# A change to a kernel

A Trainium2 kernel in raw Bass for eight cores. Each change is traced through the code before it is run; then its result is given, and at the end why.

## The inputs

From the reference program:

~~~python
kernel_name = 'mk_seq_preln_d2_jaxref_1024_3ebe4b'
~~~

The reference program's inputs, by name, type and shape, before any split over the cores:

~~~text
L0_attn_x: float32 [8, 2048, 1024]
L0_attn_norm_scale: float32 [1024]
L0_attn_w_in: float32 [1024, 4256]
L0_attn_conv_weight: float32 [4, 2048]
L0_attn_conv_bias: float32 [2048]
L0_attn_A_log: float32 [32]
L0_attn_dt_bias: float32 [32]
L0_attn_w_out: float32 [2048, 1024]
L0_ffn_W1: float32 [4096, 1024]
L0_ffn_b1: float32 [4096]
L0_ffn_W2: float32 [1024, 4096]
L0_ffn_b2: float32 [1024]
L1_attn_Wq: float32 [1024, 1024]
L1_attn_Wk: float32 [1024, 1024]
L1_attn_Wv: float32 [1024, 1024]
L1_attn_Wg: float32 [1024, 1024]
L1_attn_bg: float32 [1024]
L1_attn_Wo: float32 [1024, 1024]
L1_ffn_w_gate: int32 [3072, 1024]
L1_ffn_w_up: int32 [3072, 1024]
L1_ffn_w_down: int32 [1024, 3072]
~~~

## The kernel

This version passes the check below. Parts that the changes do not touch are left out, as marked.

~~~python
from contextlib import ExitStack
import numpy as np
import concourse.bass as bass
import concourse.mybir as mybir
from concourse.bass_utils import run_bass_kernel_spmd
from concourse.alu_op_type import AluOpType as ALU
F32 = mybir.dt.float32
BF16 = mybir.dt.bfloat16
I32 = mybir.dt.int32
AF = mybir.ActivationFunctionType
AX = mybir.AxisListType
D = 1024
T = 2048
DI = 2048
NH = 32
KC = 8
TILE = 512
PHASES = "ABCD"
class Scope:
    def __init__(self, nc, main, prefix):
        self.nc, self.main, self.prefix = nc, main, prefix
        self.stack = ExitStack()
    def sb(self, name, shape, dtype):
        return self.stack.enter_context(self.nc.sbuf_tensor(self.prefix + name, shape, dtype))
    def ps(self, name, shape, dtype):
        return self.stack.enter_context(self.nc.psum_tensor(self.prefix + name, shape, dtype))
    def sems(self, names):
        return {n: self.main.enter_context(self.nc.semaphore(self.prefix + n)) for n in names.split()}
    def close(self):
        self.stack.close()
def phase_A(nc, main, G):
    ntiles = T // TILE
    NQ = 4
    NG = 6
    NS = 8
    NU = 50
    P = Scope(nc, main, "pA_")
    xr, sid, sidb = G["xr"], G["sid"], G["sidb"]
# ... lines 39 to 46 left out
    late = ext("A_late", [128, TILE])
    lrow = ext("A_lrow", [8, TILE])
# ... lines 49 to 55 stand in the diff
    sbm = [P.sb(f"sbm{i}", [128, TILE + 4], BF16) for i in range(4)]
    halo = P.sb("halo", [128, 64], BF16)
# ... lines 58 to 64 stand in the diff
    stateb = [P.sb(f"stateb{i}", [128, DI], BF16) for i in range(2)]
    ring = [P.sb(f"ring{i}", [128, 1024], BF16) for i in range(NS)]
# ... lines 67 to 91 left out
    U = Scope(nc, main, "pAu_")
# ... lines 93 to 95 left out
    U = Scope(nc, main, "pAv_")
    xq = [U.sb(f"xq{i}", [128, TILE], BF16) for i in range(4)]
    t1 = [U.sb(f"t1_{i}", [128, TILE], F32) for i in range(2)]
    rms, var = t1
    U.close()
    eps = G["eps"]
    onesD = G["onesD"]
    U = Scope(nc, main, "pAp_")
    bank = [U.ps(f"bank{i}", [128, 512], F32) for i in range(8)]
    U.close()
    U = Scope(nc, main, "pAq_")
    bankb = [U.ps(f"bankb{i}", [128, 1024], BF16) for i in range(8)]
    U.close()
    stat = bank[6:8]
    expb = (bank[0], bank[5])
    gate_first = (3, 4, 5, 0, 2, 3)
    S = P.sems("d_ini d_late d_x0 d_x0b d_x1 d_x2 d_x3 d_c0 d_c1 d_c2 d_c3 d_c4 d_c5 d_w0 d_w1 d_w2 d_w3 d_w4 d_w5 d_w6 d_w7 "
               "d_L v_sel v_ini a_eA v_eA a_xq p_st a_ln v_ln v_xn g_res "
               "p_pj a_pj a_cx v_cv a_cv a_dt v_dt p_ms v_ms a_bt p_gt a_gt p_hT v_X v_X2 p_sU v_st a_sb g_dec "
               "d_s0 d_s1 a_ws p_E a_E v_M p_y a_y g_CE v_yg p_w p_o v_o")
    G["ring"] = [S["d_w%d" % k] for k in range(NS)], 16 * NU * ntiles // NS
    def load_piece(e, k):
        if k >= 2:
            e.wait_ge(S["a_ws"], k - 1)
        e.dma_start(ws[k % 2][:], G["B_piece"](k)).then_inc(S["d_s%d" % (k % 2)], 16)
    AFTER_SCAN = {38: 10, 40: 11, 44: 12, 46: 13, 48: 14, 49: 15}
    def x_tile(i, c):
        return xr[:, c * T + i * TILE:c * T + (i + 1) * TILE]
    CASTS = (0, 2, 6, 10, 18, 34)
    def nth_E(m):
# ... lines 126 to 133 stand in the diff
            return S["p_pj"], 18 * i + u + 1
        if u < 34:
            return S["p_gt"], 16 * i + u - 17
# ... lines 137 to 139 left out
    def sp(e):
        xv = xr[:].rearrange("p (c t) -> p c t", c=KC)
        xi = G["x_in"].rearrange("(c p) t -> p c t", p=128)
        e.dma_start(xv[:, 0:4, 0:TILE], xi[:, 0:4, 0:TILE]).then_inc(S["d_x0"], 16)
        e.dma_start(xv[:, 4:8, 0:TILE], xi[:, 4:8, 0:TILE]).then_inc(S["d_x0b"], 16)
        for i in range(ntiles):
            for u in range(NU):
# ... lines 147 to 169 left out
                if n >= NS:
                    e.wait_ge(*unit_used(n - NS))
                e.dma_start(ring[n % NS][:], wt[u]).then_inc(S["d_w%d" % (n % NS)], 16)
    def norm_sums(e, i, j):
# ... lines 174 to 180 stand in the diff
        if i > 0:
            e.wait_ge(S["g_res"], 24 * i)
            e.wait_ge(S["v_xn"], 16 * i)
        e.activation(mean[:], stat[0][:, 0:TILE], AF.Copy).then_inc(S["a_ln"], 1)
        e.wait_ge(S["a_ln"], b + 1)
        e.activation(rms[:], mean[:], AF.Square).then_inc(S["a_ln"], 1)
        e.wait_ge(S["v_ln"], 4 * i + 1)
        e.activation(rstd[:], var[:], AF.Ln, bias=eps[:, 0:1]).then_inc(S["a_ln"], 1)
        e.wait_ge(S["a_ln"], b + 3)
        e.activation(rstd[:], rstd[:], AF.Exp, scale=-0.5).then_inc(S["a_ln"], 1)
        e.wait_ge(S["v_ln"], 4 * i + 3)
# ... lines 192 to 197 stand in the diff
                     accum_out=G["acc"][:, k:k + 1]).then_inc(S["a_ws"], 1)
    def conv_silu(e, i, c):
# ... lines 200 to 204 left out
    def gate_silu(e, i, j):
        n = 16 * i + j
        r = gate_first[j] if j < NG else (j - NG) % 6
        e.wait_ge(S["p_gt"], n + 1)
        if n >= NG:
            e.wait_ge(S["v_yg"], n - NG + 1)
        e.activation(sg[n % NG][:], bank[r][:, 0:TILE], AF.Silu).then_inc(S["a_gt"], 1)
    def exp_L(e, i, p):
# ... lines 213 to 216 left out
        e.activation(eb[n % 2][:], expb[nth_eL(p) % 2][:, 0:TILE], AF.Exp, scale=-1.0).then_inc(S["a_E"], 1)
    def y_out(e, i, b):
        q, k = divmod(b, 4)
        e.wait_ge(S["p_y"], 32 * i + 2 * b + 2)
        dst = hb[:].rearrange("p (j t) -> p j t", j=16)[:, 4 * k:4 * k + 4, q * 128:(q + 1) * 128]
        e.activation(dst, bank[2 + b % 2][:, 0:TILE].rearrange("p (j t) -> p j t", j=4),
                     AF.Copy).then_inc(S["a_y"], 1)
    def state_cast(e, i, q):
        n = 4 * i + q
        e.wait_ge(S["v_st"], 2 * n + 2)
        if n >= 1:
            e.wait_ge(S["p_y"], 8 * n)
        dst = stateb[(n + 1) % 2][:].rearrange("p (j f c) -> p j f c", j=16, f=2)
# ... lines 230 to 233 left out
    def act(e):
# ... lines 235 to 250 left out
        for i in range(ntiles):
# ... lines 252 to 267 left out
            for c in range(16):
# ... lines 269 to 276 left out
                e.activation(cvt[n % 2][:], src[:, 0:TILE], AF.Identity, scale=scw[:, 4 * c + 3:4 * c + 4],
                             bias=scb[:, c:c + 1]).then_inc(S["a_pj"], 1)
                if c == 1:
# ... lines 280 to 283 left out
                    e.activation(Lst[0:32, :], R2[:], AF.Copy, scale=-1.0).then_inc(S["a_dt"], 1)
                    e.activation(R1[:], R2[:], AF.Exp).then_inc(S["a_dt"], 1)
                if c == 2:
                    e.wait_ge(S["v_dt"], 10 * i + 9)
                    e.activation(R3[:], R3[:], AF.Exp).then_inc(S["a_dt"], 1)
# ... lines 289 to 294 left out
            e.activation(BT[:], bankb[2][:, 0:256], AF.Copy).then_inc(S["a_bt"], 1)
            for j in range(NG):
# ... lines 297 to 299 left out
            for m in range(32):
# ... lines 301 to 303 left out
                e.activation(Ef[m % 4][:], expb[nth_E(m) % 2][:, 0:TILE], AF.Exp).then_inc(S["a_E"], 1)
# ... lines 305 to 309 left out
                    state_cast(e, i, m // 8)
                if m % 3 == 0 and m > 0:
# ... lines 312 to 327 stand in the diff
        e.wait_ge(S["a_ln"], 6 * i + 2)
        e.tensor_tensor(var[:], stat[1][:, 0:TILE], rms[:], ALU.subtract).then_inc(S["v_ln"], 1)
        e.wait_ge(S["a_ln"], 6 * i + 4)
        e.tensor_tensor(rms[:], rstd[:], rstd[:], ALU.mult).then_inc(S["v_ln"], 1)
        e.wait_ge(S["v_ln"], b + 2)
        e.tensor_tensor(var[:], rms[:], var[:], ALU.mult).then_inc(S["v_ln"], 1)
        e.wait_ge(S["a_ln"], 6 * i + 6)
        e.tensor_tensor(stat[1][:, 0:TILE], rstd[:], var[:], ALU.mult).then_inc(S["v_ln"], 1)
        if i > 0:
            e.wait_ge(S["p_gt"], 16 * i)
    def norm_chunk(e, i, c):
        n = 16 * i + 2 * c
        e.tensor_tensor(t1[c % 2][:], x_tile(i, c), stat[0][:, 0:TILE], ALU.subtract).then_inc(S["v_xn"], 1)
        if c == 0:
            e.wait_ge(S["v_ln"], 4 * i + 4)
# ... lines 343 to 353 stand in the diff
        e.wait_ge(S["a_dt"], 7 * i + 2)
        e.tensor_scalar(R0[:], R0[:], sdtb[:, 0:1], 0.0, ALU.add, ALU.max).then_inc(S["v_dt"], 1)
        e.wait_ge(S["a_dt"], 7 * i + 4)
        e.wait_ge(S["v_dt"], b + 1)
        e.tensor_tensor(R0[:], R0[:], R1[:], ALU.add).then_inc(S["v_dt"], 1)
        e.wait_ge(S["v_dt"], b + 2)
        e.tensor_scalar(R1[:], R0[:], negA[:, 0:1], None, ALU.mult, ALU.bypass).then_inc(S["v_dt"], 1)
        e.wait_ge(S["v_dt"], b + 3)
        for q in range(NQ):
            e.tensor_tensor_scan(R2[:, q * 128:(q + 1) * 128], ones32[:], R1[:, q * 128:(q + 1) * 128],
                                 zero32[:, 0:1], ALU.mult, ALU.add).then_inc(S["v_dt"], 1)
    def dt_second(e, i):
        e.wait_ge(S["a_dt"], 7 * i + 5)
        e.wait_ge(S["v_dt"], 10 * i + 7)
        e.scalar_tensor_tensor(Lst[32:64, :], R2[:], -1.0, Lst[0:32, :], ALU.mult,
                               ALU.subtract).then_inc(S["v_dt"], 1)
        L4 = R2[:].rearrange("p (q t) -> p q t", q=NQ)
        e.tensor_tensor(R3[:].rearrange("p (q t) -> p q t", q=NQ), L4[:, :, 127:128].broadcast_to([NH, NQ, 128]),
                        L4, ALU.subtract).then_inc(S["v_dt"], 1)
        e.wait_ge(S["a_dt"], 7 * i + 6)
        e4 = R1[:].rearrange("p (q t) -> p q t", q=NQ)
        e.tensor_tensor(eLd[:].rearrange("p (q j) -> p q j", q=NQ), bcast(spick[:], [NH, NQ, 16], 1),
                        e4[:, :, 127:128].broadcast_to([NH, NQ, 16]), ALU.mult).then_inc(S["v_dt"], 1)
# ... lines 377 to 407 left out
    def dve(e):
# ... lines 409 to 429 left out
        for i in range(ntiles):
# ... lines 431 to 446 left out
            for m in range(32):
# ... lines 448 to 452 left out
                e.tensor_tensor(Mb[m % 4][:].rearrange("p (h t) -> p h t", h=4),
                                Ef[m % 4][:].rearrange("p (h t) -> p h t", h=4),
                                bcast(bank[1][:, q * 128:(q + 1) * 128], [128, 4, 128], 1),
                                ALU.mult).then_inc(S["v_M"], 1)
                if g == 1:
                    e.wait_ge(S["p_sU"], n + 1)
                    e.wait_ge(S["g_dec"], n + 1)
                    for b in range(2):
                        e.tensor_tensor(state[:, 512 * b:512 * b + 512], state[:, 512 * b:512 * b + 512],
                                        bank[6 + b][:, 0:512], ALU.add).then_inc(S["v_st"], 1)
# ... lines 463 to 467 left out
            for j in range(16):
                e.wait_ge(S["a_gt"], 16 * i + j + 1)
                hj = hb[:, j * TILE:(j + 1) * TILE]
                e.tensor_tensor(hj, hj, sg[(16 * i + j) % NG][:], ALU.mult).then_inc(S["v_yg"], 1)
            if i + 1 < ntiles:
                norm_dve(e, i + 1)
                for c in range(KC):
# ... lines 475 to 481 stand in the diff
        e.wait_ge(S["d_x0b"], 16)
        e.dma_start(wt[2:6], W[2:6]).then_inc(S["d_c1"], 16)
# ... lines 484 to 487 left out
        for i in range(ntiles):
            for c in range(KC):
                b = 24 * i + 3 * c
                tmp = ptmp[c % 2]
                if c == 0:
                    e.wait_ge(S["a_ln"], 6 * i + 4)
                e.tensor_tensor(tmp[:], x_tile(i, c), mean[:], ALU.subtract).then_inc(S["g_res"], 1)
                e.wait_ge(S["g_res"], b + 1)
                e.tensor_tensor(tmp[:], tmp[:], rstd[:], ALU.mult).then_inc(S["g_res"], 1)
                e.wait_ge(S["g_res"], b + 2)
                e.wait_ge(S["v_xn"], 16 * i + 2 * c + 1)
                e.tensor_tensor(x_tile(i, c), x_tile(i, c), tmp[:], ALU.add).then_inc(S["g_res"], 1)
# ... lines 500 to 504 left out
            for pc in range(16):
# ... lines 506 to 508 left out
                if pc % 4 == 2:
                    e.wait_ge(S["v_ms"], 2 * i + 1)
                    if n >= 1:
                        e.wait_ge(S["v_st"], 2 * n)
# ... lines 513 to 523 left out
    def norm_pe(e, i, j):
        e.wait_ge(S["a_xq"], 16 * i + j + 1)
        e.matmul(stat[j % 2][:, 0:TILE], onesD[:], xq[(16 * i + j) % 4][:], start=(j < 2),
                 stop=(j >= 14)).then_inc(S["p_st"], 1)
# ... lines 528 to 562 left out
    def pe(e):
# ... lines 564 to 567 left out
        for i in range(ntiles):
# ... lines 569 to 610 left out
            for m in range(32):
# ... lines 612 to 635 left out
                for k in range(2):
                    j = 2 * g + k
                    col = ((m % 2) * 2 + k) * 128
                    dst = bank[2 + (m // 2) % 2][:, col:col + 128]
# ... lines 640 to 644 left out
                    op = e.matmul(dst, stateb[n % 2][:, j * 128:(j + 1) * 128],
# ... lines 646 to 654 left out
            for j in range(NG, 16):
                r = j - NG
# ... lines 657 to 662 left out
                elif r == 4:
                    e.wait_ge(S["v_X2"], 8 * (i + 1))
# ... lines 665 to 682 stand in the diff
                    for f in range(8):
# ... lines 684 to 703 stand in the diff
        if half == 0 and i > 0:
            e.wait_ge(S["v_xn"], 16 * i)
        for c in range(KC):
            e.wait_ge(S["a_xq"], 16 * i + 2 * c + half + 1)
            op = e.matmul(L["stat"][half][:, 0:TILE], L["onesD"][:],
                          L["xq"][:, (2 * c + half) * TILE:(2 * c + half + 1) * TILE],
                          start=(c == 0), stop=(c == KC - 1))
        op.then_inc(S["p_st"], 1)
def norm_act(e, S, i, L):
    e.wait_ge(S["p_st"], 2 * i + 1)
    if i > 0:
        e.wait_ge(S["v_var"], i)
    e.activation(L["m2"][:], L["stat"][0][:, 0:TILE], AF.Square).then_inc(S["a_m2"], 1)
    e.wait_ge(S["v_var"], i + 1)
    if i > 0:
        e.wait_ge(S["v_xn"], 16 * i)
# ... lines 720 to 733 stand in the diff
            e.wait_ge(S["a_rs"], 2 * i + 2)
            if free is not None:
                e.wait_ge(*free)
        e.wait_ge(S["v_xn"], n + 1)
        e.tensor_tensor(xn[:, c * TILE:(c + 1) * TILE], L["t1"][c % 2][:], L["rstd"][:],
                        ALU.mult).then_inc(S["v_xn"], 1)
def phase_B(nc, main, G, before):
    ntiles = T // TILE
    FF = 4096
    NFC = FF // 128
    NS = 8
    NW = 6
    LEAD = 6
    P = Scope(nc, main, "pB_")
    xr = G["xr"]
# ... lines 749 to 756 stand in the diff
    wsg = [P.sb(f"wsg{i}", [128, 1024], BF16) for i in range(3)]
    tot = P.sb("tot", [128, 2], F32)
# ... lines 759 to 763 left out
    L["stat"] = [P.ps(f"stat{i}", [128, 512], F32) for i in range(2)]
    S = P.sems("d_ini d_s0 d_s1 d_s2 d_s3 d_s4 d_s5 d_t0 d_t1 d_t2 d_t3 d_t4 d_t5 d_t6 d_t7 "
               "v_ini v_sc p_sc a_sg v_tn a_xq p_st a_m2 v_var a_rs v_xn p_h a_h p_o v_o")
    d_w, w0 = G["ring"]
    def place(r):
        return ("up", "down")[r // 8 % 2], r // 16, r % 8
    def piece(m):
        kind, h, k = place(m // 2)
        unit = 8 * h + k if kind == "up" else 16 + 2 * k + h
        return G["B_piece"](2 * unit + m % 2)
# ... lines 774 to 782 left out
    def load_unit(e, n):
        e.wait_ge(*unit_used(n - NS))
        e.wait_ge(S["d_t%d" % (n % NS)], 64)
        e.dma_start(ring[n % NS][:], wt[n % 32]).then_inc(d_w[n % NS], 16)
    def store_unit(e, n):
        e.wait_ge(S["v_tn"], 2 * n + 2)
        e.dma_start(wt[n], ring[n % NS][:]).then_inc(S["d_t%d" % (n % NS)], 16)
    def bank_free(e, g):
        if g >= 6:
# ... lines 792 to 794 left out
            else:
                e.wait_ge(S["v_o"], 16 * b + r - 32 + 1)
    def sp(e):
# ... lines 798 to 811 left out
    def signs(e, n):
        for m in (2 * n, 2 * n + 1):
            e.wait_ge(S["d_s%d" % (m % NW)], 16 * (m // NW + 1))
# ... lines 815 to 829 stand in the diff
            signs(e, n)
        for p in range(2):
            for r in range(32):
# ... lines 833 to 835 left out
                if kind == "up":
                    for g in range(4 * k, 4 * k + 4):
                        fc = 16 * h + g // 2
                        e.wait_ge(S["p_h"], 64 * p + 32 * h + g + 1)
# ... lines 840 to 847 stand in the diff
        for w in range(5):
            e.wait_ge(S["p_h"], (66, 74, 82, 98, 106)[w])
            G["cast_C"](e, w)
    def ternary(e, n):
        if n >= NS:
            e.wait_ge(*unit_used(n - NS))
            e.wait_ge(S["d_t%d" % (n % NS)], 16 * (n // NS))
        for m in (2 * n, 2 * n + 1):
            e.wait_ge(S["a_sg"], m + 1)
            e.scalar_tensor_tensor(ring[n % NS][:, (m % 2) * 1024:(m % 2 + 1) * 1024], ws[m % NW][:], bound(m),
                                   wsg[m % 3][:], ALU.is_gt, ALU.min).then_inc(S["v_tn"], 1)
    def add_down(e, p, r):
# ... lines 860 to 862 left out
        for a in range(2):
            i = 2 * p + a
            g = 2 * k + a
            xc = xr[:, k * T + i * TILE:k * T + (i + 1) * TILE]
            src = pkm[(96 * p + 48 * h + 32 + g) % 6][:, 0:TILE]
            e.wait_ge(S["p_o"], 32 * p + 16 * h + g + 1)
            if h == 0:
                e.scalar_tensor_tensor(xc, src, sb2[:, k:k + 1], xc, ALU.add, ALU.add).then_inc(S["v_o"], 1)
            else:
                e.tensor_tensor(xc, xc, src, ALU.add).then_inc(S["v_o"], 1)
    def dve(e):
# ... lines 874 to 876 left out
        e.reduce_sum(tot[:], G["acc"][:].rearrange("p (w m) -> p w m", w=2), axis=AX.X).then_inc(S["v_sc"], 1)
        e.wait_ge(S["p_sc"], 1)
        e.tensor_scalar(thr[:], pkm[0][:, 0:2], 1.0 / (FF * D), 1e-8, ALU.mult, ALU.max).then_inc(S["v_sc"], 1)
# ... lines 880 to 887 stand in the diff
        for p in range(2):
            for r in range(32):
                if r >= 2:
                    add_down(e, p, r - 2)
# ... lines 892 to 899 stand in the diff
        if n < 32:
            e.wait_ge(S["v_tn"], 2 * n + 2)
        else:
            e.wait_ge(d_w[n % NS], w0 + 16 * (n // NS - 3))
    def pe(e):
        for sem, v in before:
            e.wait_ge(sem, v)
# ... lines 907 to 914 stand in the diff
                kind, h, k = place(r)
                n = 32 * p + r
                base = 96 * p + 48 * h
                unit_there(e, n)
# ... lines 919 to 926 stand in the diff
                                          ring[n % NS][:, b * 1024 + c * 128:b * 1024 + (c + 1) * 128],
                                          xn[a][:, c * TILE:(c + 1) * TILE], start=(c == 0), stop=(c == KC - 1))
                        op.then_inc(S["p_h"], 1)
                else:
                    for a in range(2):
                        g = 32 + 2 * k + a
                        bank_free(e, base + g)
                        for f in range(16):
                            if k == 0:
                                e.wait_ge(S["a_h"], 64 * p + 32 * h + 2 * f + a + 1)
                            op = e.matmul(pkm[(base + g) % 6][:, 0:TILE], ring[n % NS][:, f * 128:(f + 1) * 128],
                                          hb[:, (2 * f + a) * TILE:(2 * f + a + 1) * TILE],
# ... lines 939 to 948 stand in the diff
    xr, onesD, eps = G["xr"], G["onesD"], G["eps"]
    W = G["cws"]
# ... lines 951 to 956 stand in the diff
    KVb = P.sb("KVb", [128, D], BF16)
    KS = P.sb("KS", [128, D], BF16)
    mean = P.sb("mean", [128, TILE], F32)
    var = P.sb("var", [128, TILE], F32)
    rstd = P.sb("rstd", [128, TILE], F32)
    t1 = [P.sb(f"t1_{i}", [128, TILE], F32) for i in range(2)]
    et = [P.sb(f"et{i}", [128, TILE], F32) for i in range(3)]
    xq = [P.sb(f"xq{i}", [128, TILE], BF16) for i in range(8)]
    sbg = P.sb("sbg", [128, KC], F32)
    U = Scope(nc, main, "pCu_")
    Wk = U.sb("Wk", [128, KC * D], BF16)
    U.close()
    Z = Scope(nc, main, "pCv_")
    zs = Z.sb("zs", [128, KC * TILE], F32)
    U = Scope(nc, main, "pCw_")
    kt = U.sb("kt", [128, 4 * D], BF16)
    vA = U.sb("vA", [128, 4 * 8 * 130], BF16)
    U.close()
    U = Scope(nc, main, "pCx_")
    qb = U.sb("qb", [128, KC * TILE], BF16)
    gT = U.sb("gT", [128, KC * TILE], BF16)
    U.close()
    Z.close()
    bank = [P.ps(f"bank{i}", [128, 512], F32) for i in range(8)]
    kvb, stat, rb = bank[0:3], bank[3:5], bank[5:8]
    S = P.sems("d_bg d_k0 d_k1 d_v0 d_v1 d_q d_g d_o v_ini a_xq p_st a_ln v_ln v_xn "
               "p_kv v_k1 a_k v_k a_v p_acc a_kv p_q v_q1 a_q v_q p_den v_den a_z p_g a_g v_zg p_num v_o2 p_w v_w")
# ... lines 984 to 990 stand in the diff
        o = (fc // 4) * 4096 + k * 512 + (fc % 4) * 128
        return w[:, o:o + 128]
    def sp(e):
# ... lines 994 to 1009 left out
        e.wait_ge(S["p_kv"], 16 * ntiles)
# ... lines 1011 to 1037 stand in the diff
                for half in range(2):
                    n = 8 * i + 2 * tc + half
                    e.wait_ge(S["v_k1"], n + 1)
                    e.activation(et[n % 3][:], et[n % 3][:], AF.Exp).then_inc(S["a_k"], 1)
                if i + 1 < ntiles and tc < 2:
                    for j in range(8 * tc, 8 * tc + 4):
                        norm_sums(e, i + 1, j)
                for half in range(2):
# ... lines 1046 to 1049 left out
                    dst = vA[:, tc * 1040 + half * 520:tc * 1040 + half * 520 + 520].rearrange("p (h c) -> p h c", c=65)
                    e.activation(dst[:, :, 0:64], rb[n % 3][:, 0:512].rearrange("p (h c) -> p h c", c=64),
                                 AF.Copy).then_inc(S["a_v"], 1)
                if i + 1 < ntiles and tc < 2:
                    for j in range(8 * tc + 4, 8 * tc + 8):
                        norm_sums(e, i + 1, j)
                if i + 1 < ntiles and tc == 2:
                    norm_scales(e, i + 1)
        e.wait_ge(S["p_acc"], 4 * ntiles)
        e.wait_ge(S["v_ini"], 2)
        for b in range(3):
            w = 3 if b < 2 else 2
            src = kvb[b][:, 0:130 * w].rearrange("p (j c) -> p j c", c=130)
            for half in range(2):
                r = slice(64 * half, 64 * half + 64)
                dst = KVb[r, 384 * b:384 * b + 128 * w].rearrange("p (j f c) -> p j f c", f=2, c=64)[:, :, half, :]
                e.activation(dst, src[r, :, 65 * half:65 * half + 64], AF.Copy).then_inc(S["a_kv"], 1)
                dst = KS[r, 384 * b:384 * b + 128 * w].rearrange("p (j f c) -> p j f c", f=2, c=64)[:, :, half, :]
                e.activation(dst, src[r, :, 65 * half + 64:65 * half + 65].broadcast_to([64, w, 64]),
                             AF.Copy).then_inc(S["a_kv"], 1)
        e.wait_ge(S["d_bg"], 16)
        for i in range(ntiles):
# ... lines 1072 to 1082 left out
            for j in range(KC):
# ... lines 1084 to 1087 left out
                e.activation(gT[:, j * TILE:(j + 1) * TILE], g_bank(m)[:, 0:TILE], AF.Sigmoid,
                             bias=sbg[:, j:j + 1]).then_inc(S["a_g"], 1)
# ... lines 1090 to 1101 left out
    def bank_free(e, i, r):
# ... lines 1103 to 1105 left out
        for j in range(8):
# ... lines 1107 to 1112 left out
            elif order("num", j) == r2:
                e.wait_ge(S["v_o2"], 8 * i2 + j + 1)
# ... lines 1115 to 1128 stand in the diff
        n = 16 * i + 4 * tc + half
        m = 8 * i + 2 * tc + half
# ... lines 1131 to 1133 left out
        e.tensor_scalar(et[m % 3][:], rb[n % 3][:, 0:512], 0.0, None, ALU.min, ALU.bypass).then_inc(S["v_k1"], 1)
    def k_out(e, i, tc, half):
# ... lines 1136 to 1140 left out
        e.scalar_tensor_tensor(kt[:, tc * D + half * 512:tc * D + half * 512 + 512], rb[n % 3][:, 0:512], 0.0,
                               et[m % 3][:], ALU.max, ALU.add).then_inc(S["v_k"], 1)
    def dve(e):
        for sem, v in before:
            e.wait_ge(sem, v)
# ... lines 1146 to 1154 stand in the diff
                    k_elu(e, i, tc, half)
                for half in range(2):
                    k_out(e, i, tc, half)
                if i + 1 < ntiles and tc == 2:
                    norm_var(e, i + 1)
                    for c in range(4):
                        norm_chunk(e, i + 1, c)
                if i + 1 < ntiles and tc == 3:
                    for c in range(4, 8):
                        norm_chunk(e, i + 1, c)
        for i in range(ntiles):
# ... lines 1166 to 1175 left out
            for j in range(KC):
                m = 8 * i + j
                e.wait_ge(S["p_den"], m + 1)
                e.tensor_scalar(zs[:, j * TILE:(j + 1) * TILE], bank[order("den", j) % 8][:, 0:TILE], 8.0, 8e-6,
                                ALU.mult, ALU.max).then_inc(S["v_den"], 1)
            for j in range(KC):
# ... lines 1182 to 1185 left out
                e.tensor_tensor(z, z, gT[:, j * TILE:(j + 1) * TILE], ALU.mult).then_inc(S["v_zg"], 1)
                e.wait_ge(S["v_zg"], m + 1)
                e.wait_ge(S["p_num"], m + 1)
                e.tensor_tensor(qb[:, j * TILE:(j + 1) * TILE], bank[order("num", j) % 8][:, 0:TILE], z,
                                ALU.mult).then_inc(S["v_o2"], 1)
            for dm in range(KC):
                e.wait_ge(S["p_w"], 8 * i + dm + 1)
                e.tensor_tensor(x_tile(i, dm), x_tile(i, dm), bank[order("out", dm) % 8][:, 0:TILE],
                                ALU.add).then_inc(S["v_w"], 1)
    def q_out(e, i, fc):
# ... lines 1196 to 1199 left out
        e.scalar_tensor_tensor(qb[:, fc * TILE:(fc + 1) * TILE], bank[order("q", fc) % 8][:, 0:TILE], 0.0,
                               et[m % 3][:], ALU.max, ALU.add).then_inc(S["v_q"], 1)
    def pool(e):
        for sem, v in before:
            e.wait_ge(sem, v)
        for i in range(4):
# ... lines 1206 to 1215 stand in the diff
        e.wait_ge(S["v_k"], 8 * i + 2 * tc + 2)
        e.wait_ge(S["a_v"], 8 * i + 2 * tc + 2)
# ... lines 1218 to 1221 left out
                          skip_group_check=True)
        op.then_inc(S["p_acc"], 1)
# ... lines 1224 to 1233 stand in the diff
                    w, half = (Wk, Wv)[s // 2], s % 2
                    if i == 0 and tc == 0:
                        e.wait_ge(S[("d_k0", "d_k1", "d_v0", "d_v1")[s]], 16)
                    if n >= 3:
                        i2, r2 = divmod(n - 3, 16)
                        m2 = 8 * i2 + 2 * (r2 // 4) + r2 % 2 + 1
                        if r2 % 4 < 2:
                            e.wait_ge(S["v_k"], m2)
# ... lines 1242 to 1248 stand in the diff
                if tc > 0:
                    kv_sums(e, i, tc - 1)
                elif i > 0:
                    kv_sums(e, i - 1, 3)
                if i + 1 < ntiles and tc < 2:
                    for j in range(8 * tc, 8 * tc + 8):
                        norm_pe(e, i + 1, j)
        kv_sums(e, ntiles - 1, 3)
        e.wait_ge(S["a_v"], 8 * ntiles)
        for i in range(ntiles):
            if i == 0:
                e.wait_ge(S["d_q"], 32)
            for fc in range(KC):
# ... lines 1262 to 1265 left out
                for k in range(KC):
                    op = e.matmul(bank[r % 8][:, 0:TILE], block(Wq, k, fc), xs(i, k), start=(k == 0), stop=(k == KC - 1))
# ... lines 1268 to 1300 left out
    return dict(sp=sp, act=act, dve=dve, pool=pool, pe=pe, end=[(S["v_w"], 8 * ntiles)])
def phase_D(nc, main, G, before):
    ntiles = T // TILE
# ... lines 1304 to 1306 left out
    P = Scope(nc, main, "pD_")
    xr, x_out = G["xr"], G["x_out"]
    x_out_r = x_out.rearrange("(c p) t -> p c t", p=128)
    xr_r = xr[:].rearrange("p (c t) -> p c t", c=KC)
    wgus, wds, C = G["wgus"], G["wds"], G["S_cast"]
    L = norm_tensors(P, G)
    xn = [P.sb(f"xn{i}", [128, KC * TILE], BF16) for i in range(2)]
# ... lines 1314 to 1318 left out
    L["stat"] = [P.ps(f"stat{i}", [128, 512], F32) for i in range(2)]
    S = P.sems("d_fin a_xq p_st a_m2 v_var a_rs v_xn "
               "p_g p_u a_g v_h p_o v_o")
# ... lines 1322 to 1335 left out
    def sp(e):
# ... lines 1337 to 1357 left out
        for dm in range(KC):
            e.wait_ge(S["v_o"], 8 * (ntiles - 1) + dm + 1)
            e.dma_start(x_out_r[:, dm, T - TILE:T], xr_r[:, dm, T - TILE:T]).then_inc(S["d_fin"], 16)
        e.wait_ge(S["d_fin"], 16 * (ntiles - 1 + KC))
    def act(e):
# ... lines 1363 to 1367 left out
        for i in range(ntiles):
            for fc in range(NFC):
# ... lines 1370 to 1375 left out
                e.activation(gs[n % 3][:], bank(56 * i + 2 * fc)[:, 0:TILE], AF.Silu,
                             scale=1.0 / 127.0).then_inc(S["a_g"], 1)
# ... lines 1378 to 1382 left out
    def dve(e):
# ... lines 1384 to 1386 left out
        for i in range(ntiles):
# ... lines 1388 to 1395 left out
            if i + 1 < ntiles:
                free = (S["p_u"], 24 * i) if i > 0 else None
                norm_dve(e, S, i + 1, xr, L, xn[(i + 1) % 2], free)
            for dm in range(KC):
                xc = xr[:, dm * T + i * TILE:dm * T + (i + 1) * TILE]
# ... lines 1401 to 1434 left out
    return dict(sp=sp, act=act, dve=dve, pool=pool, pe=pe, end=[(S["v_o"], 8 * ntiles)])
def build_fused(phases=PHASES):
    nc = bass.Bass("TRN2", target_bir_lowering=False)
    main = ExitStack()
    P = Scope(nc, main, "")
    x_in = nc.dram_tensor("x_in", [D, T], F32, kind="ExternalInput").ap()
    identf = nc.dram_tensor("identf", [128, 128], F32, kind="ExternalInput").ap()
    x_out = nc.dram_tensor("x_out", [D, T], F32, kind="ExternalOutput").ap()
    xr = P.sb("xr", [128, KC * T], F32)
    sid = P.sb("sid", [128, 128], F32)
    sidb = P.sb("sidb", [128, 128], BF16)
    onesD = P.sb("onesD", [128, 128], BF16)
    eps = P.sb("eps", [128, 1], F32)
    S = P.sems("d_id v_init d_fin")
    wgu = nc.dram_tensor("D_wgu", [24, 128, 2048], I32, kind="ExternalInput").ap()
    wd = nc.dram_tensor("D_wd", [8, 128, 3072], I32, kind="ExternalInput").ap()
    wgus = nc.dram_tensor("D_wgu_scr", [24, 128, 2048], BF16).ap()
    wds = nc.dram_tensor("D_wd_scr", [8, 128, 3072], BF16).ap()
    cw = nc.dram_tensor("C_W", [5, 2, 128, 4096], F32, kind="ExternalInput").ap()
    cws = nc.dram_tensor("C_W_scr", [5, 2, 128, 4096 + 64], BF16).ap()[:, :, :, 0:4096]
# ... lines 1455 to 1461 stand in the diff
    G["B_piece"] = piece_B
    def cast_C(e, w):
# ... lines 1464 to 1470 left out
        e.dma_start(wds[2 * i:2 * i + 2], wd[2 * i:2 * i + 2]).then_inc(S_cast["d_cd"], 16)
    G["cast_C"], G["cast_D"] = cast_C, cast_D
# ... lines 1473 to 1478 stand in the diff
        done = part["end"]
        parts.append(part)
    block = main.enter_context(nc.Block())
    @block.sync
    def _(e):
        e.dma_start(sid[:], identf).then_inc(S["d_id"], 16)
        for part in parts:
            part["sp"](e)
        if "D" not in phases:
            for sem, v in done:
                e.wait_ge(sem, v)
            e.dma_start(x_out.rearrange("(c p) t -> p c t", p=128),
                        xr[:].rearrange("p (c t) -> p c t", c=KC)).then_inc(S["d_fin"], 16)
# ... lines 1492 to 1498 left out
    def _(e):
# ... lines 1500 to 1502 left out
        e.memset(eps[:], 1e-5).then_inc(S["v_init"], 1)
# ... lines 1504 to 1517 left out
def _units_A(w_in, w_out):
    pad = np.zeros((D, 32), np.float32)
    B, C = w_in[:, 4128:4192], w_in[:, 4192:4256]
# ... lines 1521 to 1536 left out
def _prep_inputs(inputs):
# ... lines 1538 to 1565 left out
    xs = np.asarray(inputs["L0_attn_x"], np.float32)
# ... lines 1567 to 1578 left out
~~~

## The check

Each version is built for the chip and then run in the instruction-level simulator with its race detector on. The run must end, and the outputs must be finite and agree with the reference within bounds. A version can fail by a data race, a semaphore race, a deadlock, NaN or inf, wrong values, a read of memory that it has not written, or a refusal by the build. The simulator fills memory that was never written with NaN and refuses most reads of bytes that still belong to an earlier tile. The race detector takes semaphore waits and drains, with what follows from them, as order. Queue order serves between TensorE's matmuls and transposes, except in the row-tile case below; on another engine it does not order a compute instruction's write after an earlier compute instruction's read, whatever the distance. It also counts as data races, when nothing orders them, two engines on one PSUM bank and 32-partition quadrant, reads included; two matmuls from different row tiles of one tiling mode into one bank and quadrant; and two Pool instructions in which different Q7 cores both read or both write the same 16 partitions, the cores being counted from each operand's start partition. A wait on an engine's compute instruction covers its earlier compute instructions. Most reads of SBUF or PSUM bytes last written under another tensor's name are refused, padding included.

## Change 1, to the kernel above

~~~diff
--- before.py
+++ after.py
@@ -49,7 +49,12 @@
     pick = ext("A_pick", [NH, 16])
     halfs = ext("A_half", [NH, 128])
     wt = nc.dram_tensor("A_wt_scr", [NU, 128, 1024 + 32], BF16).ap()[:, :, 0:1024]
-    xn = P.sb("xn", [128, KC * TILE], BF16)
+    xn = G["xn0"]
+    U = Scope(nc, main, "pAx_")
+    xn1 = U.sb("xn1", [128, KC * TILE], BF16)
+    G["xn1"] = xn1
+    U.close()
+    Xd = [P.sb(f"Xd{i}", [128, 16 * 192], BF16) for i in range(2)]
     mean = P.sb("mean", [128, TILE], F32)
     rstd = P.sb("rstd", [128, TILE], F32)
     ptmp = [P.sb(f"ptmp{i}", [128, TILE], F32) for i in range(2)]
@@ -58,7 +63,6 @@
     ws = [P.sb(f"ws{i}", [128, 1024], F32) for i in range(2)]
     hb = P.sb("hb", [128, 16 * TILE], BF16)
     sg = [P.sb(f"sg{i}", [128, TILE], BF16) for i in range(NG)]
-    Xd = [P.sb(f"Xd{i}", [128, 16 * 192], BF16) for i in range(2)]
     Rh = P.sb("Rh", [72, NH * 128], BF16)
     Lst = P.sb("Lst", [72, TILE], BF16)
     state = P.sb("state", [128, 1024], F32)
@@ -126,8 +130,8 @@
         return 4 + m + max(0, min((m - 1) // 2, 12))
     def nth_eL(p):
         return p if p < 4 else 7 + 3 * (p - 4)
-    def out_bank(dm):
-        return bank[(10 + dm) % 6] if dm < 6 else bank[dm]
+    def out_bank(i, dm):
+        return bank[(10 + dm) % 6] if dm < 6 or i == ntiles - 1 else bank[dm]
     def unit_used(n):
         i, u = divmod(n, NU)
         if u < 18:
@@ -174,7 +178,7 @@
         n = 16 * i + j
         if n >= 4:
             e.wait_ge(S["p_st"], n - 3)
-        e.activation(xq[n % 4][:], x_tile(i, j // 2), AF.Square if j % 2 else AF.Copy).then_inc(S["a_xq"], 1)
+        e.activation(xq[n % 4][:], x_tile(i % ntiles, j // 2), AF.Square if j % 2 else AF.Copy).then_inc(S["a_xq"], 1)
     def norm_scales(e, i):
         b = 6 * i
         e.wait_ge(S["p_st"], 16 * i + 15)
@@ -192,6 +196,17 @@
         e.activation(var[:], var[:], AF.Ln, bias=epsr[:, 0:1]).then_inc(S["a_ln"], 1)
         e.wait_ge(S["a_ln"], b + 5)
         e.activation(var[:], var[:], AF.Exp, scale=-0.5).then_inc(S["a_ln"], 1)
+    def plain_scales(e, a):
+        n = ntiles + a
+        b = 6 * ntiles + 3 * a
+        e.wait_ge(S["p_st"], 16 * n + 15)
+        e.wait_ge(S["v_xn"], 16 * n)
+        e.wait_ge(S["g_res"], 24 * ntiles)
+        e.activation(rms[:], stat[0][:, 0:TILE], AF.Square).then_inc(S["a_ln"], 1)
+        e.wait_ge(S["v_ln"], 4 * ntiles + a + 1)
+        e.activation(rstd[:], var[:], AF.Ln, bias=eps[:, 0:1]).then_inc(S["a_ln"], 1)
+        e.wait_ge(S["a_ln"], b + 2)
+        e.activation(rstd[:], rstd[:], AF.Exp, scale=-0.5).then_inc(S["a_ln"], 1)
     def sum_piece(e, k):
         e.wait_ge(S["d_s%d" % (k % 2)], 16 * (k // 2 + 1))
         e.activation(ws[k % 2][:], ws[k % 2][:], AF.Abs,
@@ -312,16 +327,22 @@
                     sum_piece(e, 16 * i + m // 3 - 1)
             y_out(e, i, 15)
             for j in range(NG, 16):
-                if i + 1 < ntiles and j < NG + 8:
-                    if j == NG:
+                if j < NG + 8:
+                    if j == NG and i + 1 < ntiles:
                         e.wait_ge(S["d_x%d" % (i + 1)], 16)
                     norm_sums(e, i + 1, 2 * (j - NG))
                     norm_sums(e, i + 1, 2 * (j - NG) + 1)
                 gate_silu(e, i, j)
             if i + 1 < ntiles:
                 norm_scales(e, i + 1)
+            else:
+                plain_scales(e, 0)
+                for j in range(16):
+                    norm_sums(e, ntiles + 1, j)
             for k in range(16 * i + 10, 16 * i + 16):
                 sum_piece(e, k)
+                if i + 1 == ntiles and k % 16 == 12:
+                    plain_scales(e, 1)
     def norm_dve(e, i):
         b = 4 * i
         e.wait_ge(S["p_st"], 16 * i + 16)
@@ -343,11 +364,23 @@
         e.wait_ge(S["v_xn"], n + 1)
         e.scalar_tensor_tensor(xn[:, c * TILE:(c + 1) * TILE], t1[c % 2][:], snsc[:, c:c + 1], stat[1][:, 0:TILE],
                                ALU.mult, ALU.mult).then_inc(S["v_xn"], 1)
+    def plain_dve(e, a, dst):
+        n = ntiles + a
+        b = 6 * ntiles + 3 * a
+        e.wait_ge(S["p_st"], 16 * n + 16)
+        e.wait_ge(S["a_ln"], b + 1)
+        e.tensor_tensor(var[:], stat[1][:, 0:TILE], rms[:], ALU.subtract).then_inc(S["v_ln"], 1)
+        e.wait_ge(S["p_gt"], 16 * ntiles)
+        e.wait_ge(S["a_ln"], b + 3)
+        for c in range(KC):
+            e.tensor_tensor(t1[c % 2][:], x_tile(a, c), stat[0][:, 0:TILE], ALU.subtract).then_inc(S["v_xn"], 1)
+            e.wait_ge(S["v_xn"], 16 * n + 2 * c + 1)
+            e.tensor_tensor(dst[:, c * TILE:(c + 1) * TILE], t1[c % 2][:], rstd[:], ALU.mult).then_inc(S["v_xn"], 1)
     def add_out(e, i, dm):
         if dm == 0:
             e.wait_ge(S["g_res"], 24 * (i + 1))
         e.wait_ge(S["p_o"], 8 * i + dm + 1)
-        e.tensor_tensor(x_tile(i, dm), x_tile(i, dm), out_bank(dm)[:, 0:TILE], ALU.add).then_inc(S["v_o"], 1)
+        e.tensor_tensor(x_tile(i, dm), x_tile(i, dm), out_bank(i, dm)[:, 0:TILE], ALU.add).then_inc(S["v_o"], 1)
     def dt_first(e, i):
         b = 10 * i
         e.wait_ge(S["a_pj"], 18 * i + 1)
@@ -475,7 +508,12 @@
                     norm_chunk(e, i + 1, c)
                     if c >= 5:
                         add_out(e, i, c - 5)
-            for dm in range(3 if i + 1 < ntiles else 0, KC):
+            else:
+                plain_dve(e, 0, xn)
+                for dm in range(4):
+                    add_out(e, i, dm)
+                plain_dve(e, 1, xn1)
+            for dm in range(3 if i + 1 < ntiles else 4, KC):
                 add_out(e, i, dm)
     def pool(e):
         e.dma_start(wt[0:2], W[0:2]).then_inc(S["d_c0"], 16)
@@ -665,18 +703,22 @@
                 else:
                     e.wait_ge(S["a_gt"], 16 * i + j - 5)
                 project(e, i, 18 + j, bank[r % 6]).then_inc(S["p_gt"], 1)
-                if i + 1 < ntiles and r < 8:
+                if r < 8:
                     if r == 0:
                         e.wait_ge(S["v_st"], 8 * (i + 1))
                     norm_pe(e, i + 1, 2 * r)
                     norm_pe(e, i + 1, 2 * r + 1)
             for dm in range(KC):
+                if i + 1 == ntiles and dm == 4:
+                    e.wait_ge(S["v_xn"], 16 * (ntiles + 1))
+                    for j in range(16):
+                        norm_pe(e, ntiles + 1, j)
                 if dm < 6:
                     e.wait_ge(S["a_gt"], 16 * i + 11 + dm)
                 elif i + 1 < ntiles:
                     e.wait_ge(S["v_xn"], 16 * (i + 2))
                 else:
-                    e.wait_ge(S["v_st"], 8 * (i + 1))
+                    e.wait_ge(S["v_o"], 8 * i + dm - 5)
                 for half in range(2):
                     n = NU * i + 34 + 2 * dm + half
                     e.wait_ge(S["d_w%d" % (n % NS)], 16 * (n // NS + 1))
@@ -684,20 +726,21 @@
                         j = 8 * half + f
                         if dm == 0:
                             e.wait_ge(S["v_yg"], 16 * i + j + 1)
-                        op = e.matmul(out_bank(dm)[:, 0:TILE], ring[n % NS][:, f * 128:(f + 1) * 128],
+                        op = e.matmul(out_bank(i, dm)[:, 0:TILE], ring[n % NS][:, f * 128:(f + 1) * 128],
                                       hb[:, j * TILE:(j + 1) * TILE], start=(j == 0), stop=(j == 15))
                     op.then_inc(S["p_w" if half == 0 else "p_o"], 1)
     P.close()
-    return dict(sp=sp, act=act, dve=dve, pool=pool, pe=pe, end=[(S["v_o"], 8 * ntiles), (S["a_ws"], 64)])
+    return dict(sp=sp, act=act, dve=dve, pool=pool, pe=pe, end=[(S["v_o"], 8 * ntiles), (S["a_ws"], 64), (S["v_xn"], 16 * (ntiles + 2))])
 def norm_tensors(P, G):
     return dict(onesD=G["onesD"], eps=G["eps"], xq=P.sb("xq", [128, 16 * TILE], BF16),
                 m2=P.sb("m2", [128, TILE], F32), var=P.sb("var", [128, TILE], F32),
                 rstd=P.sb("rstd", [128, TILE], F32), t1=[P.sb(f"t1_{i}", [128, TILE], F32) for i in range(2)])
-def norm_cast(e, S, i, j, xr, L):
+def norm_cast(e, S, i, j, xr, L, tile=None):
+    tile = i if tile is None else tile
     if j == 0 and i > 0:
         e.wait_ge(S["p_st"], 2 * i)
     c = j // 2
-    e.activation(L["xq"][:, j * TILE:(j + 1) * TILE], xr[:, c * T + i * TILE:c * T + (i + 1) * TILE],
+    e.activation(L["xq"][:, j * TILE:(j + 1) * TILE], xr[:, c * T + tile * TILE:c * T + (tile + 1) * TILE],
                  AF.Square if j % 2 else AF.Copy).then_inc(S["a_xq"], 1)
 def norm_pe(e, S, i, L):
     for half in range(2):
@@ -720,14 +763,15 @@
     e.activation(L["rstd"][:], L["var"][:], AF.Ln, bias=L["eps"][:, 0:1]).then_inc(S["a_rs"], 1)
     e.wait_ge(S["a_rs"], 2 * i + 1)
     e.activation(L["rstd"][:], L["rstd"][:], AF.Exp, scale=-0.5).then_inc(S["a_rs"], 1)
-def norm_dve(e, S, i, xr, L, xn, free):
+def norm_dve(e, S, i, xr, L, xn, free, tile=None):
+    tile = i if tile is None else tile
     e.wait_ge(S["p_st"], 2 * i + 2)
     e.wait_ge(S["a_m2"], i + 1)
     if i > 0:
         e.wait_ge(S["a_rs"], 2 * i - 1)
     e.tensor_tensor(L["var"][:], L["stat"][1][:, 0:TILE], L["m2"][:], ALU.subtract).then_inc(S["v_var"], 1)
     for c in range(KC):
-        xc = xr[:, c * T + i * TILE:c * T + (i + 1) * TILE]
+        xc = xr[:, c * T + tile * TILE:c * T + (tile + 1) * TILE]
         n = 16 * i + 2 * c
         e.tensor_tensor(L["t1"][c % 2][:], xc, L["stat"][0][:, 0:TILE], ALU.subtract).then_inc(S["v_xn"], 1)
         if c == 0:
@@ -749,8 +793,9 @@
     b1T = nc.dram_tensor("B_b1T", [128, NFC], F32, kind="ExternalInput").ap()
     b2T = nc.dram_tensor("B_b2T", [128, KC], F32, kind="ExternalInput").ap()
     wt = nc.dram_tensor("B_wt_scr", [32, 128, 2048], BF16).ap()
+    P.sb("xn1", [128, KC * TILE], BF16)
+    xn = [G["xn0"], G["xn1"]]
     L = norm_tensors(P, G)
-    xn = [P.sb(f"xn{i}", [128, KC * TILE], BF16) for i in range(2)]
     hb = P.sb("hb", [128, 32 * TILE], BF16)
     ring = [P.sb(f"ring{i}", [128, 2048], BF16) for i in range(NS)]
     ws = [P.sb(f"ws{i}", [128, 1024], F32) for i in range(NW)]
@@ -815,15 +860,13 @@
             if m >= 3:
                 e.wait_ge(S["v_tn"], m - 2)
             e.activation(wsg[m % 3][:], ws[m % NW][:], AF.Sign, bias=bound(m)).then_inc(S["a_sg"], 1)
-    def norm_tile(e, i):
+    def norm_tile(e, n):
         for j in range(16):
-            norm_cast(e, S, i, j, xr, L)
-        norm_act(e, S, i, L)
+            norm_cast(e, S, n, j, xr, L, (n + 2) % 4)
+        norm_act(e, S, n, L)
     def act(e):
         for sem, v in before:
             e.wait_ge(sem, v)
-        for i in range(2):
-            norm_tile(e, i)
         e.wait_ge(S["d_ini"], 32)
         e.wait_ge(S["v_sc"], 3)
         for n in range(LEAD):
@@ -840,8 +883,10 @@
                         e.activation(hb[:, g * TILE:(g + 1) * TILE], pkm[(96 * p + 48 * h + g) % 6][:, 0:TILE], AF.Gelu,
                                      bias=sb1[:, fc:fc + 1]).then_inc(S["a_h"], 1)
                 if p == 0 and r == 25:
-                    for i in range(2, 4):
-                        norm_tile(e, i)
+                    for n in range(2):
+                        norm_tile(e, n)
+                if p == 1 and r == 25:
+                    norm_tile(e, 2)
     def pool(e):
         for sem, v in before:
             e.wait_ge(sem, v)
@@ -880,8 +925,6 @@
         e.wait_ge(S["v_sc"], 2)
         e.tensor_scalar(thr[:], thr[:], 0.5, None, ALU.mult, ALU.bypass).then_inc(S["v_sc"], 1)
         e.wait_ge(S["v_sc"], 3)
-        for i in range(2):
-            norm_dve(e, S, i, xr, L, xn[i], None)
         e.wait_ge(S["d_ini"], 32)
         for n in range(LEAD):
             ternary(e, n)
@@ -892,8 +935,10 @@
                 if p == 0 and r + LEAD < 32:
                     ternary(e, r + LEAD)
                 if p == 0 and r in (28, 30):
-                    i = r // 2 - 12
-                    norm_dve(e, S, i, xr, L, xn[i % 2], (S["p_h"], 64))
+                    n = r // 2 - 14
+                    norm_dve(e, S, n, xr, L, xn[n], (S["p_h"], 64), n + 2)
+                if p == 1 and r == 28:
+                    norm_dve(e, S, 2, xr, L, xn[0], (S["p_h"], 128), 0)
             add_down(e, p, 30)
             add_down(e, p, 31)
     def unit_there(e, n):
@@ -907,8 +952,6 @@
         e.wait_ge(S["v_ini"], 1)
         e.wait_ge(S["v_sc"], 1)
         e.matmul(pkm[0][:, 0:2], onesf[:], tot[:], start=True, stop=True).then_inc(S["p_sc"], 1)
-        for i in range(2):
-            norm_pe(e, S, i, L)
         e.wait_ge(S["v_sc"], 2)
         for p in range(2):
             for r in range(32):
@@ -919,8 +962,8 @@
                 if kind == "up":
                     for g in range(4 * k, 4 * k + 4):
                         b, a = g // 2 % 2, g % 2
-                        if r == 0 and b == 0:
-                            e.wait_ge(S["v_xn"], 16 * (2 * p + a + 1))
+                        if p == 1 and r == 0 and b == 0:
+                            e.wait_ge(S["v_xn"], 16 * (a + 1))
                         bank_free(e, base + g)
                         for c in range(KC):
                             op = e.matmul(pkm[(base + g) % 6][:, 0:TILE],
@@ -939,10 +982,12 @@
                                           start=(f == 0), stop=(f == 15))
                         op.then_inc(S["p_o"], 1)
                 if p == 0 and r in (26, 29):
-                    norm_pe(e, S, 2 + (r - 26) // 3, L)
+                    norm_pe(e, S, (r - 26) // 3, L)
+                if p == 1 and r == 26:
+                    norm_pe(e, S, 2, L)
     G["ring"] = d_w, w0 + 16 * 32 // NS
     P.close()
-    return dict(sp=sp, act=act, dve=dve, pool=pool, pe=pe, end=[(S["v_o"], 64)])
+    return dict(sp=sp, act=act, dve=dve, pool=pool, pe=pe, end=[(S["v_o"], 64), (S["v_xn"], 48)])
 def phase_C(nc, main, G, before):
     ntiles = T // TILE
     P = Scope(nc, main, "pC_")
@@ -951,6 +996,7 @@
     cast = G["S_cast"]
     bgT = nc.dram_tensor("C_bgT", [128, KC], F32, kind="ExternalInput").ap()
     xn = P.sb("xn", [128, KC * T], BF16)
+    xn0 = G["xn0"]
     Wv = P.sb("Wv", [128, KC * D], BF16)
     Wq = P.sb("Wq", [128, KC * D], BF16)
     Wg = P.sb("Wg", [128, KC * D], BF16)
@@ -984,7 +1030,9 @@
     def x_tile(i, c):
         return xr[:, c * T + i * TILE:c * T + (i + 1) * TILE]
     def xs(i, k):
-        return xn[:, k * T + i * TILE:k * T + (i + 1) * TILE]
+        if i == 0:
+            return xn0[:, k * TILE:(k + 1) * TILE]
+        return xn[:, (i * KC + k) * TILE:(i * KC + k + 1) * TILE]
     def half_of(w, h):
         return w[:, 4096 * h:4096 * h + 4096]
     def block(w, k, fc):
@@ -1011,27 +1059,24 @@
         for h in range(2):
             e.dma_start(half_of(Wv, h), W[4, h]).then_inc(S["d_o"], 16)
     def norm_sums(e, i, j):
-        n = 16 * i + j
+        n = 16 * (i - 1) + j
         if n >= 8:
             e.wait_ge(S["p_st"], n - 7)
         e.activation(xq[n % 8][:], x_tile(i, j // 2), AF.Square if j % 2 else AF.Copy).then_inc(S["a_xq"], 1)
     def norm_scales(e, i):
-        e.wait_ge(S["p_st"], 16 * i + 16)
-        if i > 0:
-            e.wait_ge(S["v_xn"], 16 * i)
+        e.wait_ge(S["p_st"], 16 * i)
+        if i > 1:
+            e.wait_ge(S["v_xn"], 16 * (i - 1))
         e.activation(mean[:], stat[0][:, 0:TILE], AF.Copy).then_inc(S["a_ln"], 1)
-        e.wait_ge(S["a_ln"], 4 * i + 1)
+        e.wait_ge(S["a_ln"], 4 * i - 3)
         e.activation(rstd[:], mean[:], AF.Square).then_inc(S["a_ln"], 1)
-        e.wait_ge(S["v_ln"], i + 1)
+        e.wait_ge(S["v_ln"], i)
         e.activation(rstd[:], var[:], AF.Ln, bias=eps[:, 0:1]).then_inc(S["a_ln"], 1)
-        e.wait_ge(S["a_ln"], 4 * i + 3)
+        e.wait_ge(S["a_ln"], 4 * i - 1)
         e.activation(rstd[:], rstd[:], AF.Exp, scale=-0.5).then_inc(S["a_ln"], 1)
     def act(e):
         for sem, v in before:
             e.wait_ge(sem, v)
-        for j in range(16):
-            norm_sums(e, 0, j)
-        norm_scales(e, 0)
         e.wait_ge(S["v_ini"], 1)
         for i in range(ntiles):
             for tc in range(4):
@@ -1115,14 +1160,14 @@
             elif order("out", j) == r2:
                 e.wait_ge(S["v_w"], 8 * i2 + j + 1)
     def norm_var(e, i):
-        e.wait_ge(S["p_st"], 16 * i + 16)
-        e.wait_ge(S["a_ln"], 4 * i + 2)
+        e.wait_ge(S["p_st"], 16 * i)
+        e.wait_ge(S["a_ln"], 4 * i - 2)
         e.tensor_tensor(var[:], stat[1][:, 0:TILE], rstd[:], ALU.subtract).then_inc(S["v_ln"], 1)
     def norm_chunk(e, i, c):
-        n = 16 * i + 2 * c
+        n = 16 * (i - 1) + 2 * c
         e.tensor_tensor(t1[c % 2][:], x_tile(i, c), mean[:], ALU.subtract).then_inc(S["v_xn"], 1)
         if c == 0:
-            e.wait_ge(S["a_ln"], 4 * i + 4)
+            e.wait_ge(S["a_ln"], 4 * i)
         e.wait_ge(S["v_xn"], n + 1)
         e.tensor_tensor(xs(i, c), t1[c % 2][:], rstd[:], ALU.mult).then_inc(S["v_xn"], 1)
     def k_elu(e, i, tc, half):
@@ -1146,9 +1191,6 @@
         e.memset(vA[:], 1.0).then_inc(S["v_ini"], 1)
         e.memset(KVb[:], 0.0)
         e.memset(KS[:], 0.0).then_inc(S["v_ini"], 1)
-        norm_var(e, 0)
-        for c in range(KC):
-            norm_chunk(e, 0, c)
         for i in range(ntiles):
             for tc in range(4):
                 for half in range(2):
@@ -1206,10 +1248,10 @@
             e.wait_ge(S["p_kv"], 12 + 16 * i)
             G["cast_D"](e, i)
     def norm_pe(e, i, j):
-        if j == 0 and i > 0:
-            e.wait_ge(S["v_ln"], i)
-            e.wait_ge(S["a_ln"], 4 * (i - 1) + 1)
-        e.wait_ge(S["a_xq"], 16 * i + j + 1)
+        if j == 0 and i > 1:
+            e.wait_ge(S["v_ln"], i - 1)
+            e.wait_ge(S["a_ln"], 4 * (i - 2) + 1)
+        e.wait_ge(S["a_xq"], 16 * (i - 1) + j + 1)
         e.matmul(stat[j % 2][:, 0:TILE], onesD[:], xq[(16 * i + j) % 8][:], start=(j < 2),
                  stop=(j >= 14)).then_inc(S["p_st"], 1)
     def kv_sums(e, i, tc):
@@ -1224,10 +1266,9 @@
     def pe(e):
         for sem, v in before:
             e.wait_ge(sem, v)
-        for j in range(16):
-            norm_pe(e, 0, j)
         for i in range(ntiles):
-            e.wait_ge(S["v_xn"], 16 * (i + 1))
+            if i > 0:
+                e.wait_ge(S["v_xn"], 16 * i)
             for tc in range(4):
                 for s in range(4):
                     n = 16 * i + 4 * tc + s
@@ -1242,7 +1283,7 @@
                         else:
                             e.wait_ge(S["a_v"], m2)
                     for k in range(KC):
-                        op = e.matmul(rb[n % 3][:, 0:512], xn[:, k * T + i * TILE + tc * 128:k * T + i * TILE + tc * 128 + 128],
+                        op = e.matmul(rb[n % 3][:, 0:512], xs(i, k)[:, tc * 128:tc * 128 + 128],
                                       w[:, 4096 * half + k * 512:4096 * half + k * 512 + 512],
                                       start=(k == 0), stop=(k == KC - 1))
                     op.then_inc(S["p_kv"], 1)
@@ -1455,7 +1496,9 @@
     wB = nc.dram_tensor("B_W", [32, 128, 2048], F32, kind="ExternalInput").ap()
     acc = P.sb("acc", [128, 64], F32)
     S_cast = P.sems("d_cgu d_cd d_cc")
-    G = dict(xr=xr, sid=sid, sidb=sidb, onesD=onesD, eps=eps,
+    Z = Scope(nc, main, "")
+    xn0 = Z.sb("xn0", [128, KC * TILE], BF16)
+    G = dict(xr=xr, xn0=xn0, sid=sid, sidb=sidb, onesD=onesD, eps=eps,
              x_in=x_in, d_id=S["d_id"], x_out=x_out, wgus=wgus, wds=wds, cws=cws, acc=acc, S_cast=S_cast)
     def piece_B(m):
         return wB[m // 2][:, (m % 2) * 1024:(m % 2 + 1) * 1024]
@@ -1473,6 +1516,8 @@
     done = [(S["v_init"], 1)]
     parts = []
     for name, make in (("A", phase_A), ("B", phase_B), ("C", phase_C), ("D", phase_D)):
+        if name == "C":
+            Z.close()
         if name not in phases:
             continue
         part = make(nc, main, G) if name == "A" else make(nc, main, G, done)
~~~

### Trace

**Step 1. Hunks in order.**
- A tensors: `xn` becomes `G["xn0"]`; `xn1` (8192 B per partition) is opened and closed before `Xd` (2 x 6144 B), so it overlays `Xd`.
- `out_bank(i, dm)`: the last tile uses banks 0-5 only.
- `norm_sums` reads tile `i % ntiles`; `plain_scales` is new (a_ln, rms, rstd).
- ACT tail: sums for n=4 and n=5, with `plain_scales(1)` among the pieces.
- `plain_dve` (v_ln, v_xn, t1); DVE tail order.
- PE tail: `norm_pe` for 4 and 5, v_o waits for dm 6 and 7, A's end gains v_xn 96.
- `norm_cast`/`norm_dve` gain `tile`; B takes xn0/xn1, drops its first two norms, renumbers the others and adds n=2 for tile 0.
- C: tile 0 from `xn0`, `xn` laid out tile first, all norm counts down one tile.
- Build: scope `Z` holds xn0 and closes before C.

**Step 2. Do the overlaid names share addresses as meant?** xn0 is the last printed top-level allocation. A's printed lines put xn1 first in its scope; B reserves `P.sb("xn1")` ahead of `norm_tensors`. Both then lie just past xn0. A's lines 39 to 46 are left out; nothing printed places a tensor there. B reads through `G["xn1"]`, the name that wrote the bytes. In C, `xn` is the first printed `P.sb`, so its first 8192 B cover xn0. `xs` uses elements from `(i*KC+k)*TILE` for i >= 1, beginning at element 4096, byte 8192. Tile 0 is read as xn0. No byte crosses names. Space: A swaps 8192 B for 8192 B, B swaps two for two, and C allocates after the release.

**Step 3. Is Xd still live when xn1 is written?** `plain_dve` waits `p_gt` 64, after the last tile's 16 gate projections. PE issued every scan matmul before those, and MATMULs complete in order, so the Xd readers are done. The xn0 write in `plain_dve(0)` is covered by the same wait: the last projection reading xn is the last gate.

**Step 4. A's counts.** Four norms leave v_ln 16, a_ln 24, v_xn 64, p_st 64. For a=0: b=24; Square gives 25, DVE subtract v_ln 17, Ln 26, Exp 27. For a=1: b=27, v_ln 18, a_ln 28 to 30. The waits `4 * ntiles + a + 1`, `b + 2` and `b + 3` match. v_xn runs 65-80 and 81-96, matching the end value 96.

**Step 5. t1 is rms and var; do they collide?** `rms, var = t1`. Square writes t1[0] after v_xn 64 (80 for a=1), so earlier DVE reads are over. DVE subtract reads t1[0] and writes t1[1]; ACT's Ln waits for it. DVE rewrites t1[0] only after a_ln b+3, which follows Ln, which followed the subtract. The t1[1] write at c=1 comes after Ln read var. At c=2, t1[0] was read by c=0's multiply; c=1's wait `16 * n + 3` covers that. The subtract for a=1 rewrites t1[1], read by c=7's multiply: `a_ln` 28 comes from ACT after v_xn 80. rstd is also read by Pool; the g_res 96 wait closes that.

**Step 6. PSUM banks.** norm_pe(4) overwrites banks 6 and 7 after v_st 32, when DVE has read the state sums. norm_pe(5) waits v_xn 80, after DVE's last stat read and, through a_ln, ACT's. Last-tile outputs: dm 0-7 give banks 4,5,0,1,2,3,4,5. dm=6 waits v_o 25 (dm 0 added) and dm=7 waits 26. dm 0-5 keep the a_gt waits 59 to 64, which free gates j=10 to 15. Banks 6 and 7 are no longer output banks, so the plain norms have them alone.

**Step 7. Can the tail of A lock?** PE issues dm 0-3, then waits v_xn 80. DVE gets there from p_st 80, a_ln 27 and p_gt 64, all before that wait. ACT then casts n=80 to 95, each needing p_st n-3: 77 at first, 92 at the last, and PE supplies these as casts arrive. DVE `add_out` 0-3 needs p_o 25 to 28, already issued. `plain_scales(1)` stands after piece 60. Its SP load at unit 44 is gated by ring use at unit 35, which is dm 0, so it arrives without dm 4. Piece 62's load needs a_ws 61, before `plain_scales(1)`; piece 63's needs 62, after it. `plain_scales(1)` needs p_st 95 and DVE's subtract, neither behind later weights. SP lines 147 to 169 are left out, but the printed `load_piece` and table show no cycle.

**Step 8. Does ACT read finished residuals?** Tiles 0 and 1 are read during tile 3. DVE's `add_out` for them precedes later v_yg increments, on which `gate_silu` waited. Pool's g_res writes preceded `add_out`. Ordered.

**Step 9. B.** All engines start after v_xn 96, so p=0 reads ready xn0 and xn1. PE's `v_sc` 2 wait still protects pkm[0]. At p=0, n=0,1 normalise tiles 2,3: `(n+2) % 4` on ACT agrees with `n + 2` on DVE. p_h 64 frees both buffers, and p=1 waits v_xn 16 and 32. For n=2, ACT at r=25 reads tile 0: p=1's up groups passed `bank_free`, which for group 101 looks at group 95 and v_o 32, so the residual is final and p_h carries the order. PE r=26 needs v_xn 32 (from r=30 of p=0) and a_xq 33-48. DVE r=28 needs p_st 6, a_m2 3, a_rs 6 and p_h 128. By then DVE has done `add_down` of r=26, so PE is not held before r=26. xn[0]'s last up readers are covered by 128. The total v_xn is 48, as in the end list.

**Step 10. C renumbering.** For i=1: sums n=0-15, p_st 16, a_ln 1, v_ln 1, a_ln 3, then 4; chunks v_xn 1-16; PE waits 16 at i=1. For i=2: norm_pe waits v_ln 1 and a_ln 1, norm_scales v_xn 16, a_ln 5. For i=3: `4*i - 3` is 9, v_ln 3, v_xn 48 at the end; PE waits 48. The xq slot `(16*i+j) % 8` equals `(16*(i-1)+j) % 8`. The removed first norm leaves no printed wait on its counts. At i=0 PE relies on B's v_xn 48. Gate projections lie in lines left out; the printed q path uses `xs`.

**Step 11. Operands.** The new vector ops take one PSUM input at most and write SBUF fp32 or bf16. The Trainium skill's page on PSUM lists two PSUM tensor inputs as the fault; none occurs. All semaphores keep one incrementing engine.

**Step 12. Weighing.** No fault was found. The riskiest access is B reading xn1 over former Xd bytes, closed by `e.wait_ge(S["p_gt"], 16 * ntiles)` for the write and `(S["v_xn"], 16 * (ntiles + 2))` for the read. Remaining doubt lies in unseen allocations and overlays. The forecast is a pass.

Verdict before the run: it passes the check (chance of passing: 85 in 100).

### Result

The version passed the check.

## Why change 1 passed

A near version read memory that it had not written, or went out of bounds:

~~~text
RuntimeError: Attempt to read data for sbuf tensor pB_xn1 (id: 89) accessed memory that's potentially conflicting with
  - pAx_xn1 (line 24, 
~~~

From that version to this one:

~~~diff
--- before.py
+++ after.py
@@ -53,4 +53,5 @@
     U = Scope(nc, main, "pAx_")
     xn1 = U.sb("xn1", [128, KC * TILE], BF16)
+    G["xn1"] = xn1
     U.close()
     Xd = [P.sb(f"Xd{i}", [128, 16 * 192], BF16) for i in range(2)]
@@ -793,5 +794,6 @@
     b2T = nc.dram_tensor("B_b2T", [128, KC], F32, kind="ExternalInput").ap()
     wt = nc.dram_tensor("B_wt_scr", [32, 128, 2048], BF16).ap()
-    xn = [G["xn0"], P.sb("xn1", [128, KC * TILE], BF16)]
+    P.sb("xn1", [128, KC * TILE], BF16)
+    xn = [G["xn0"], G["xn1"]]
     L = norm_tensors(P, G)
     hb = P.sb("hb", [128, 32 * TILE], BF16)
@@ -995,4 +997,5 @@
     bgT = nc.dram_tensor("C_bgT", [128, KC], F32, kind="ExternalInput").ap()
     xn = P.sb("xn", [128, KC * T], BF16)
+    xn0 = G["xn0"]
     Wv = P.sb("Wv", [128, KC * D], BF16)
     Wq = P.sb("Wq", [128, KC * D], BF16)
@@ -1028,4 +1031,6 @@
         return xr[:, c * T + i * TILE:c * T + (i + 1) * TILE]
     def xs(i, k):
+        if i == 0:
+            return xn0[:, k * TILE:(k + 1) * TILE]
         return xn[:, (i * KC + k) * TILE:(i * KC + k + 1) * TILE]
     def half_of(w, h):
~~~

The weakest place is the handover of normalised tiles across a phase boundary: phase A writes bytes that B reads, and B rewrites xn0 for C to read. The check refuses most reads of bytes last written under another tensor's name. The near version's B allocated its own `P.sb("xn1", [128, KC * TILE], BF16)` and read through it. Its message names `pB_xn1` reading memory that conflicts with `pAx_xn1`: right bytes, wrong name.

Here `G["xn1"] = xn1` exports A's handle, `xn = [G["xn0"], G["xn1"]]` reads and rewrites under it, and the bare `P.sb("xn1", ...)` only keeps B's other tensors off those bytes. C has the same risk with `xn` lying over xn0: `if i == 0: return xn0[...]` reads tile 0 under the writer's name, and tiles 1 to 3 start at byte 8192, past it. The near run stopped in B, so that C would have been refused next is likely, not run.

Order holds too. xn1 overlays the first 8192 of the 12288 bytes of the two `Xd` buffers; `e.wait_ge(S["p_gt"], 16 * ntiles)` puts the write after the TensorE reads of `Xd`, and `(S["v_xn"], 16 * (ntiles + 2))` puts B after all 96 increments. The naming rule comes from the check's text and the message.

On a chip. No chip run of this version is shown, and a pass in the simulator leaves that open.

The trace in hindsight. The forecast was right. Step 2 decided it: B "reads through `G["xn1"]`, the name that wrote the bytes", and tile 0 in C "is read as xn0"; the near version's message confirms that this naming matters. Step 3 closes the overlay on `Xd` and step 4's counts recount to 96, 30 and 18.

Rechecked, in step 9: "for group 101 looks at group 95 and v_o 32". Up groups in p=1 start at base 96, and group 101 less 6 is 95, the last down group of p=0, whose count is 32; so this stands. Step 3 has one false clause: PE did not issue every scan matmul before all 16 gate projections, since only those of `for j in range(NG, 16)`, the last ten, are issued after the scan loop. A count of 64 still needs the last of them, so the step's conclusion stands.

Steps 2, 7 and 10 rested partly on left-out allocations, the sync queue's loads and the gate projections; the pass settles those for the simulator.

To carry over. When one phase's SBUF result is handed to a later phase in overlaid scopes, check that every later read uses the handle that wrote the bytes, that a reservation keeps other tensors off them, and that the phase's end waits cover the last write.
